# A change to a kernel

A Trainium2 kernel in raw Bass for eight cores. Each change is traced through the code before it is run; then its result is given, and at the end why.

## The inputs

From the reference program:

~~~python
kernel_name = 'mk_seq_postln_d2_jaxref_r8_5086c0'
~~~

The reference program's inputs, by name, type and shape, before any split over the cores:

~~~text
L0_attn_x: float32 [16, 256, 128]
L0_attn_log_A: float32 [128, 32]
L0_attn_B_w: float32 [32, 128]
L0_attn_B_b: float32 [32]
L0_attn_C_w: float32 [32, 128]
L0_attn_C_b: float32 [32]
L0_attn_D_skip: float32 [128]
L0_attn_dt_w: float32 [128, 128]
L0_attn_dt_b: float32 [128]
L0_ffn_w_freq_real: float32 [128, 128]
L0_ffn_w_freq_imag: float32 [128, 128]
L0_ffn_bias: float32 [128]
L1_attn_xk: float32 [4, 128, 128]
L1_attn_xv: float32 [4, 128, 128]
L1_attn_time_decay: float32 [128, 1]
L1_attn_time_first: float32 [128, 1]
L1_attn_time_mix_k: float32 [1, 1, 128]
L1_attn_time_mix_v: float32 [1, 1, 128]
L1_attn_time_mix_r: float32 [1, 1, 128]
L1_attn_Wk: float32 [128, 128]
L1_attn_Wv: float32 [128, 128]
L1_attn_Wr: float32 [128, 128]
L1_attn_Wo: float32 [128, 128]
L1_ffn_w_gate: float32 [352, 128]
L1_ffn_w_up: float32 [352, 128]
L1_ffn_w_down: float32 [128, 352]
~~~

## The kernel

This version passes the check below. Parts that the changes do not touch are left out, as marked.

~~~python
from contextlib import ExitStack
import numpy as np
import concourse.bass as bass
from concourse import mybir
F32 = mybir.dt.float32
BF16 = mybir.dt.bfloat16
I32 = mybir.dt.int32
ALU = mybir.AluOpType
ACT = mybir.ActivationFunctionType
AX = mybir.AxisListType
CORES = 8
P = 128
BATCH, SEQ = 16, 256
NSEQ = BATCH // CORES
T = NSEQ * SEQ
NT = T // P
TPS = SEQ // P
NST = 32
DL = P // NST
NG = P // DL
QD = P // 32
FF = 352
FCH = [(0, 128), (128, 128), (256, 96)]
NFT = len(FCH)
QB = 16
WGU = 2 * NFT * P
WQN = WGU + FF
LN_EPS = 1e-5
K_CLAMP, K_EPS = 60.0, 1e-8
EXP_MASK = 0x7F800000
X_STEPS = 9
LEAD = 3
HALF_DOWN = 1.0 - 2.0 ** -24
MAGIC = 1.5 * 2.0 ** 22
(V_DTB, V_BB, V_CB, V_D, V_DECAY, V_FIRST, V_MK, V_MV, V_MR, V_BIAS, V_LOGA) = range(11)
NV = V_LOGA + NG
F_DT = NV
F_ID4 = F_DT + P
F_S0 = F_ID4 + 32
F_BC = F_S0 + QD * DL
F_X = F_BC + 2 * NST
F_RED = F_X + T
F_ID = F_RED + 60
F_END = F_ID + P
F_SECOND = F_X + SEQ
(W_FR, W_FI, W_COS, W_SIN, W_NSIN, W_K, W_V, W_R, W_O, W_CEN, W_G) = range(11)
NW = W_CEN + 1
(C_LAM0, C_FIRST, C_LAM, C_EPS, C_D1, C_1MK, C_1MV, C_1MR) = range(8)
NGL = NG // QD
NF, NM = 2, 6
NB, NH = 4, 8
ITEMS = [((g, g + 1), s) for s in range(NSEQ) for g in range(0, NG, 2)]
NI = len(ITEMS)
N0 = NI // NSEQ
BATCHES = [[i, i + 1] for i in range(0, NI, 2)]
BATCH_OF = [b for b, items in enumerate(BATCHES) for _ in items]
B0 = BATCH_OF[N0 - 1] + 1
RED_LAG = 5
VEC_READS = (NI - 1,)
READ_COUNT = [sum(j not in VEC_READS for j in range(i + 1)) for i in range(NI)]
READ_COUNT_V = [sum(j in VEC_READS for j in range(i + 1)) for i in range(NI)]
DT_BANK, U_BANK = (0, 1), (2, 3, 4)
Y_BANK = (5, 6)
NU_BANK = len(U_BANK)
Z_BANK, B_BC, C_BC = 1, 7, 4
PREP_BANK = 7
UNITS = [(0, 0, TPS)] + [(1, t, 1) for t in range(TPS)]
NU = len(UNITS)
TILES_TO = [s * TPS + t0 + n for s, t0, n in UNITS]
UNIT_OF = [u for u, (_, _, n) in enumerate(UNITS) for _ in range(n)]
A_BANK, B_BANK = (7, 0, 2), (4, 1, 3)
V_BANK, V_COL = (Y_BANK[0], A_BANK[1], A_BANK[2]), (0, SEQ, SEQ)
G_BANK, UP_BANK = (7, 4, 0, 2), (5, 6, 1, 3)
def build(nc, first_in, mats, wq_in, out):
    with ExitStack() as ctx:
        def sb(name, shape, dt=F32):
            return ctx.enter_context(nc.sbuf_tensor(name, shape, dt))
        def sem(name):
            return ctx.enter_context(nc.semaphore(name))
        def sems(name, n=NU):
            return [sem(f"{name}{i}") for i in range(n)]
        first = sb("first", [P, F_END])
        vec, w_dt, id4, w_bc = first[:, 0:NV], first[:, F_DT:F_DT + P], first[:, F_ID4:F_S0], first[:, F_BC:F_X]
        id_first = first[:, F_S0:F_BC]
        xt, red, ident = first[:, F_X:F_RED], first[:, F_RED:F_ID], first[:, F_ID:F_END]
        bc_rep = sb("bc_rep", [P, 2, DL, NST])
        mat = sb("mat", [P, NW + 1, P])
        wq = sb("wq", [P, WQN])
        idle = sb("idle", [P, T], BF16)
        cst = sb("cst", [P, 8])
        asc = sb("asc", [P, NG])
        zeros = sb("zeros", [P, SEQ])
        lam_row = sb("lam_row", [P, SEQ])
        nhalf = sb("nhalf", [P, TPS])
        diag = sb("diag", [P, P])
# ... lines 96 to 104 left out
        wmix = sb("wmix", [P, 6, P])
        wgT = sb("wgT", [P, FF])
        wuT = sb("wuT", [P, FF])
        wdT = sb("wdT", [P, len(FCH), P])
        wn = sb("wn", [P, WQN])
        wp = sb("wp", [P, WQN])
# ... lines 111 to 125 left out
        def both(name, shape, dt=F32):
            return [sb(f"{name}{s}", shape, dt) for s in range(NSEQ)]
# ... lines 128 to 134 left out
        x2T = both("x2T", [P, SEQ + 1])
        kc = both("kc", [P, SEQ])
        kce = both("kce", [P, SEQ])
        kv = both("kv", [P, SEQ])
        kve = both("kve", [P, SEQ])
        sk = both("sk", [P, SEQ + 1])
# ... lines 141 to 155 left out
        def tiles(name, shape, dt=F32):
            return [sb(f"{name}{t}", shape, dt) for t in range(NT)]
# ... lines 158 to 163 left out
        hri = tiles("hri", [P, FF // QB])
        hqT = tiles("hqT", [P, len(FCH) * P])
        ss4 = tiles("ss4", [P, 1])
        ve4 = tiles("ve4", [P, 1])
        rs4 = tiles("rs4", [P, 1])
        yo = tiles("yo", [P, P])
        bank = [ctx.enter_context(nc.psum_tensor(f"bank{i}", [P, T], F32)) for i in range(8)]
# ... lines 171 to 183 left out
        red_ok = sem("batch_reduced")
        y_sb = sem("y_out"); l1_mm = sem("centred_product")
        sq1 = sem("norm1_squares"); rs1 = sem("norm1_rstd"); zc_ok = sem("fourier_rows")
        sq2 = sem("norm2_squares"); rs2 = sem("norm2_rstd"); x2_ok = sem("x2_rows")
        x2_tr = sem("x2_transposed"); x2T_ok = sem("x2_transposed_out")
        k_mm = sem("key_product"); v_mm = sem("value_product"); r_mm = sem("gate_product")
        k_min = sem("key_clamped"); kc_ok = sem("key_exp"); kce_ok = sem("key_first")
        kv_ok = sem("key_value"); kve_ok = sem("key_value_first"); sk_ok = sem("key_scan")
        skv_ok = sem("key_value_scan"); wk_ok = sem("denominator"); wkv_ok = sem("numerator")
        rec_ok = sem("denominator_inverse"); th_ok = sem("gate_tanh"); o1_ok = sem("gated_numerator")
        oT_ok = sem("time_mix"); z3_mm = sem("time_mix_rows")
        sq3 = sem("norm3_squares"); rs3 = sem("norm3_rstd"); x3_ok = sem("x3_rows")
        xq_v = sems("x_quant_vector"); xq_tr = sem("x_quant_transposed"); xqT_ok = sem("x_quant_out")
        gu_mm = sems("gate_up", NT); hg_ok = sems("silu", NT); h_v = sems("h_quant_vector", NT)
# ... lines 198 to 200 left out
        def blocks(a):
            return a.rearrange("p (b e) -> p b e", e=QB)
        def spread(s):
            return s.unsqueeze(2).to_broadcast([P, s.shape[1], QB])
        def seqs(a):
            return a.rearrange("p (s t) -> p s t", s=NSEQ)
        def tile(a, i):
            return a[:, i * P:(i + 1) * P]
        def cols(u):
            _, t0, n = UNITS[u]
            return slice(t0 * P, (t0 + n) * P)
        def tiles_of(u):
            _, t0, n = UNITS[u]
            return range(t0, t0 + n)
        def seq_cols(s):
            return slice(s * SEQ, (s + 1) * SEQ)
        def slots(a, i):
            return a[:, seq_cols(ITEMS[i][1])].unsqueeze(1).to_broadcast([P, 2, SEQ])
# ... lines 219 to 221 left out
        def _(sp):
            sp.dma_start(first[:, 0:F_SECOND], first_in[:, 0:F_SECOND]).then_inc(s_first, 16)
            sp.dma_start(first[:, F_SECOND:], first_in[:, F_SECOND:]).then_inc(s_second, 16)
            sp.dma_start(wq[:, :], wq_in).then_inc(s_wq, 16)
            sp.dma_start(mat[:, W_FR:NW, :], mats[:, W_FR:NW, :]).then_inc(s_late, 16)
            for s in range(NSEQ):
                for j, (dt_done, u_done, n) in enumerate(((hi_dt, hi_u, 1), (hi_dt, hi_u, 2), (lo_dt, lo_u, 2))):
                    sp.wait_ge(dt_done, 2 * s + n)
                    sp.wait_ge(u_done, 2 * s + n)
# ... lines 231 to 238 left out
        def _(pool):
# ... lines 240 to 252 left out
            def lowest(s):
                c = seq_cols(s)
                for k, (hi, lo) in enumerate(((hi_dt, lo_dt), (hi_u, lo_u))):
                    pool.wait_ge(hi, 2 * s + 2)
                    pool.wait_ge(lo, 2 * s + 1)
                    nc.gpsimd.tensor_tensor(part[:, k, 2, c], rest[:, k, c], part[:, k, 1, c], ALU.subtract).then_inc(lo, 1)
            lowest(0)
            pool.wait_ge(c_ok, 1)
            def second_rest():
                c = seq_cols(1)
                for k, (whole, hi, lo) in enumerate(((dtt, hi_dt, lo_dt), (uu, hi_u, lo_u))):
                    pool.wait_ge(hi, 3)
                    nc.gpsimd.tensor_tensor(rest[:, k, c], whole[:, c], part[:, k, 0, c], ALU.subtract).then_inc(lo, 1)
# ... lines 266 to 273 left out
            def read(i):
                if i == N0:
                    pool.wait_ge(c_ok, 2)
                pool.wait_ge(state_ok, i + 1)
                if i >= NH:
                    pool.wait_ge(red_ok, BATCH_OF[i - NH] + 1)
                nc.gpsimd.tensor_tensor(seqs(pp[i % NH][:, :]), seqs(hh[i % NH][:, :]), slots(crep, i),
                                        ALU.mult).then_inc(read_g, 1)
            def rsqrt(i, u, squares, done):
                s, t0, n = UNITS[u]
                w = slice(t0, t0 + n)
                pool.wait_ge(squares, TILES_TO[u])
                nc.gpsimd.tensor_scalar(ve[s][:, i, w], ss[s][:, i, w], 1.0 / P, LN_EPS, ALU.mult, ALU.add).then_inc(done, 1)
                pool.wait_ge(done, 2 * u + 1)
                nc.gpsimd.tensor_tensor(rstd[s][:, i, w], ve[s][:, i, w], nhalf[:, w], ALU.pow).then_inc(done, 1)
            def numerator(u):
                s, c = UNITS[u][0], cols(u)
                pool.wait_ge(kve_ok, u + 1)
                pool.wait_ge(skv_ok, u + 1)
                nc.gpsimd.tensor_tensor(wkv[s][:, c], kve[s][:, c], skv[s][:, c], ALU.add).then_inc(wkv_ok, 1)
            def gated(u):
                s, c = UNITS[u][0], cols(u)
                pool.wait_ge(wkv_ok, u + 1)
                pool.wait_ge(th_ok, 2 * u + 2)
                nc.gpsimd.tensor_tensor(o1[s][:, c], th[s][:, c], wkv[s][:, c], ALU.mult).then_inc(o1_ok, 1)
            def normalise_h(t):
                pool.wait_ge(h_v[t], 4)
                nc.gpsimd.tensor_tensor(blocks(hn[t][:, :]), blocks(hv[t][:, :]), spread(hri[t][:, :]),
                                        ALU.mult).then_inc(h_g[t], 1)
            def requantise_h(t):
                pool.wait_ge(h_v[t], 7)
                nc.gpsimd.tensor_tensor(hn[t][:, :], hn[t][:, :], hp[t][:, :], ALU.subtract).then_inc(h_g[t], 1)
                pool.wait_ge(h_g[t], 2)
                nc.gpsimd.tensor_tensor(blocks(hv[t][:, :]), blocks(hn[t][:, :]), spread(hsc[t][:, :]),
                                        ALU.mult).then_inc(h_g[t], 1)
            def back_on_scales(begin, end):
                c, b = slice(begin, end), slice(begin // QB, end // QB)
                pool.wait_ge(w_steps, 6)
                nc.gpsimd.tensor_tensor(wn[:, c], wn[:, c], wp[:, c], ALU.subtract).then_inc(w_pool, 1)
                pool.wait_ge(w_pool, 4 if begin else 2)
                nc.gpsimd.tensor_tensor(blocks(wq[:, c]), blocks(wn[:, c]), spread(wsc[:, b]), ALU.mult).then_inc(w_pool, 1)
            def rsqrt4(t):
                pool.wait_ge(sq4[t], 1)
                nc.gpsimd.tensor_scalar(ve4[t][:, :], ss4[t][:, :], 1.0 / P, LN_EPS, ALU.mult, ALU.add).then_inc(rs4_ok[t], 1)
                pool.wait_ge(rs4_ok[t], 1)
                nc.gpsimd.tensor_tensor(rs4[t][:, :], ve4[t][:, :], nhalf[:, 0:1], ALU.pow).then_inc(rs4_ok[t], 1)
            for i in range(NI):
                if i not in VEC_READS:
                    read(i)
                if i == 3:
                    second_dt_u()
                if i == 5:
                    second_rest()
                if i == 7:
                    lowest(1)
                if i == 10:
                    pool.wait_ge(w_steps, 3)
                    nc.gpsimd.tensor_tensor(blocks(wn[:, :]), blocks(wq[:, :]), spread(wri[:, :]), ALU.mult).then_inc(w_pool, 1)
                if i == N0 + 4:
                    rsqrt(0, 0, sq1, rs1)
                if i == N0 + 6:
                    rsqrt(1, 0, sq2, rs2)
            numerator(0)
            gated(0)
            rsqrt(0, 1, sq1, rs1)
            rsqrt(0, 2, sq1, rs1)
            rsqrt(1, 1, sq2, rs2)
            rsqrt(2, 0, sq3, rs3)
            rsqrt(1, 2, sq2, rs2)
            back_on_scales(0, WGU)
            numerator(1)
            gated(1)
            numerator(2)
            gated(2)
            rsqrt(2, 1, sq3, rs3)
            rsqrt(2, 2, sq3, rs3)
            back_on_scales(WGU, WQN)
            normalise_h(0)
            normalise_h(1)
            requantise_h(0)
            requantise_h(1)
            normalise_h(2)
            normalise_h(3)
            requantise_h(2)
            for t in range(NT):
                rsqrt4(t)
        @block.scalar
        def _(act):
            def step(ins, name):
                prepared[name] = len(prepared) + 1
                ins.then_inc(a_prep, 1)
            nc.scalar.preload_act_table_set("natural_log_exp_and_others")
# ... lines 366 to 379 left out
            def decay(i):
                act.wait_ge(dt_sp, i + 1)
                if i >= NB:
                    act.wait_ge(state_ok, i - NB + 1)
                a, dt = seqs(av[i % NB][:, :]), seqs(bank[DT_BANK[i % 2]][:, :])
                for k, g in enumerate(ITEMS[i][0]):
                    ins = nc.scalar.activation(a[:, k, 1:SEQ], dt[:, k, 1:SEQ], ACT.Exp, scale=asc[:, g:g + 1])
                ins.then_inc(decay_ok, 1)
            def split_high(s):
                c = seq_cols(s)
                act.wait_ge(dt_ok, s + 1)
                nc.scalar.activation(part[:, 0, 0, c], dtt[:, c], ACT.Copy).then_inc(hi_dt, 1)
                act.wait_ge(u_ok, s + 1)
                nc.scalar.activation(part[:, 1, 0, c], uu[:, c], ACT.Copy).then_inc(hi_u, 1)
            def split_middle(s):
                c = seq_cols(s)
                act.wait_ge(lo_dt, 2 * s + 1)
                nc.scalar.activation(part[:, 0, 1, c], rest[:, 0, c], ACT.Copy).then_inc(hi_dt, 1)
                act.wait_ge(lo_u, 2 * s + 1)
                nc.scalar.activation(part[:, 1, 1, c], rest[:, 1, c], ACT.Copy).then_inc(hi_u, 1)
            def first_c():
                act.wait_ge(c_mm, 1)
                nc.scalar.activation(crep[:, seq_cols(0)], bank[C_BC][:, 0:SEQ], ACT.Identity,
                                     bias=vec[:, V_CB:V_CB + 1]).then_inc(c_ok, 1)
            def second_b_c():
                c = seq_cols(1)
                act.wait_ge(c_mm, 2)
                nc.scalar.activation(brep[:, c], bank[PREP_BANK][:, 0:SEQ], ACT.Identity,
                                     bias=vec[:, V_BB:V_BB + 1]).then_inc(b_ok, 1)
                nc.scalar.activation(crep[:, c], bank[PREP_BANK][:, SEQ:T], ACT.Identity,
                                     bias=vec[:, V_CB:V_CB + 1]).then_inc(c_ok, 1)
# ... lines 411 to 432 left out
                    act.wait_ge(p_prep, 1)
                    step(nc.scalar.activation(pq[:, :, :], bank[PREP_BANK][:, 0:2 * P].rearrange("p (a b) -> p a b", b=P),
                                              ACT.Copy, scale=1.0 / P), 'pq')
                if g == 13:
                    act.wait_ge(p_prep, 2)
                    step(nc.scalar.activation(mfftT[:, :], bank[PREP_BANK][:, 0:P], ACT.Copy), 'mfftT')
                if g == 15:
                    act.wait_ge(p_prep, 3)
                    step(nc.scalar.activation(mfftC[:, :], bank[PREP_BANK][:, 0:P], ACT.Copy), 'mfftC')
                if g == 17:
                    act.wait_ge(p_prep, 4)
                    step(nc.scalar.activation(mat[:, W_G, :], bank[PREP_BANK][:, 0:P], ACT.Copy), 'G')
                    step(nc.scalar.activation(cb_rep[:, :], bank[PREP_BANK][:, P:2 * P], ACT.Copy), 'cb')
                    step(nc.scalar.activation(woc[:, :], bank[PREP_BANK][:, 2 * P:3 * P], ACT.Copy, scale=0.5), 'woc')
                if 9 <= g < 12:
                    i = g - 9
                    if i == 0:
                        act.wait_ge(s_late, 16)
                    step(nc.scalar.activation(wmix[:, 2 * i, :], mat[:, W_K + i, :], ACT.Copy,
                                              scale=vec[:, V_MK + i:V_MK + i + 1]), f'mix {2 * i}')
                    step(nc.scalar.activation(wmix[:, 2 * i + 1, :], mat[:, W_K + i, :], ACT.Copy,
                                              scale=cst[:, C_1MK + i:C_1MK + i + 1]), f'mix {2 * i + 1}')
            def gate_up_weights():
                for o, b, name, n in ((wgT, UP_BANK[0], 'wgT', 5), (wuT, G_BANK[0], 'wuT', 6)):
                    act.wait_ge(p_prep, n)
                    step(nc.scalar.activation(o[:, :], bank[b][:, 0:FF], ACT.Copy), name)
            def down_weights():
                act.wait_ge(p_prep, 7)
                for j, (_, n) in enumerate(FCH):
                    step(nc.scalar.activation(wdT[0:n, j, :], bank[A_BANK[1]][0:n, j * P:(j + 1) * P], ACT.Copy), f'wdT {j}')
            def y_out(u):
                s, c = UNITS[u][0], cols(u)
                act.wait_ge(red_ok, (B0, len(BATCHES))[s])
                nc.scalar.activation(yT[s][:, c], bank[Y_BANK[s]][:, c], ACT.Copy).then_inc(y_sb, 1)
            def squares(i, u, src, done):
                s = UNITS[u][0]
                for k, t in enumerate(tiles_of(u)):
                    nc.scalar.activation(squared[:, i, s, t, :], src(k, t), ACT.Square,
                                         accum_out=ss[s][:, i, t:t + 1]).then_inc(done, 1)
            def squares1(u):
                act.wait_ge(l1_mm, u + 1)
                squares(0, u, lambda k, t: bank[A_BANK[u]][:, 2 * k * P:(2 * k + 1) * P], sq1)
            def squares2(u):
                act.wait_ge(zc_ok, TILES_TO[u])
                squares(1, u, lambda k, t: zc[UNITS[u][0]][:, t, :], sq2)
            def x2_rows(u):
                s = UNITS[u][0]
                act.wait_ge(rs2, 2 * u + 2)
                for t in tiles_of(u):
                    nc.scalar.activation(x2[s][:, t, :], zc[s][:, t, :], ACT.Copy, scale=rstd[s][:, 1, t:t + 1]).then_inc(x2_ok, 1)
            def x2_out(u):
                s, c = UNITS[u][0], cols(u)
                act.wait_ge(x2_tr, u + 1)
                nc.scalar.activation(x2T[s][:, c.start + 1:c.stop + 1], bank[A_BANK[u]][:, 0:c.stop - c.start],
                                     ACT.Copy).then_inc(x2T_ok, 1)
            def key(u):
                s, c = UNITS[u][0], cols(u)
                act.wait_ge(k_min, u + 1)
                nc.scalar.activation(kc[s][:, c], kc[s][:, c], ACT.Exp).then_inc(kc_ok, 1)
                act.wait_ge(kc_ok, u + 1)
                nc.scalar.activation(kce[s][:, c], kc[s][:, c], ACT.Identity, bias=cst[:, C_EPS:C_EPS + 1],
                                     scale=cst[:, C_FIRST:C_FIRST + 1]).then_inc(kce_ok, 1)
            def gate(u):
                s, c = UNITS[u][0], cols(u)
                act.wait_ge(r_mm, u + 1)
                nc.scalar.activation(th[s][:, c], bank[B_BANK[u]][:, 0:c.stop - c.start], ACT.Tanh, scale=0.5).then_inc(th_ok, 1)
                act.wait_ge(th_ok, 2 * u + 1)
                nc.scalar.activation(th[s][:, c], th[s][:, c], ACT.Identity, bias=1.0).then_inc(th_ok, 1)
            def key_value_first(u):
                s, c = UNITS[u][0], cols(u)
                act.wait_ge(kv_ok, u + 1)
                nc.scalar.activation(kve[s][:, c], kv[s][:, c], ACT.Copy, scale=cst[:, C_FIRST:C_FIRST + 1]).then_inc(kve_ok, 1)
            def squares3(u):
                act.wait_ge(z3_mm, u + 1)
                squares(2, u, lambda k, t: tile(bank[A_BANK[u]][:, :], k), sq3)
            def x3_rows(u):
                s = UNITS[u][0]
                act.wait_ge(rs3, 2 * u + 2)
                for k, t in enumerate(tiles_of(u)):
                    nc.scalar.activation(tile(x3[s][:, :], t), tile(bank[A_BANK[u]][:, :], k), ACT.Copy,
                                         scale=rstd[s][:, 2, t:t + 1]).then_inc(x3_ok, 1)
            def xq_out(u):
                s, c = UNITS[u][0], cols(u)
                act.wait_ge(xq_tr, u + 1)
                nc.scalar.activation(xqT[s][:, c], bank[B_BANK[u]][:, SEQ:SEQ + c.stop - c.start], ACT.Copy).then_inc(xqT_ok, 1)
            def silu(t):
                act.wait_ge(gu_mm[t], 1)
                nc.scalar.activation(hg[t][:, :], bank[G_BANK[t]][:, 0:FF], ACT.Silu).then_inc(hg_ok[t], 1)
            def h_out(t):
                act.wait_ge(h_tr[t], 1)
                nc.scalar.activation(hqT[t][:, 0:2 * P], bank[UP_BANK[t]][:, 0:2 * P], ACT.Copy).then_inc(hqT_ok[t], 1)
                nc.scalar.activation(hqT[t][0:96, 2 * P:3 * P], bank[UP_BANK[t]][0:96, 2 * P:3 * P], ACT.Copy).then_inc(hqT_ok[t], 1)
            def squares4(t):
                s, i = divmod(t, TPS)
                act.wait_ge(z4_mm[t], 1)
                nc.scalar.activation(squared[:, 3, s, i, :], bank[G_BANK[t]][:, 0:P], ACT.Square,
                                     accum_out=ss4[t][:, :]).then_inc(sq4[t], 1)
            def out_rows(t):
                act.wait_ge(rs4_ok[t], 2)
                nc.scalar.activation(yo[t][:, :], bank[G_BANK[t]][:, 0:P], ACT.Copy, scale=rs4[t][:, :]).then_inc(yo_ok[t], 1)
            split_high(0)
            act.wait_ge(a_prep, prepared['A'])
            for i in range(NI):
                decay(i)
                if i == 0:
                    split_middle(0)
                    first_c()
                if i == 7:
                    split_high(1)
                if i == 9:
                    split_middle(1)
                if i == N0 - 2:
                    nc.scalar.preload_act_table_set("exp_and_others")
                prep(i)
                if i == N0 + 4:
                    y_out(0)
                if i == N0 + 5:
                    squares1(0)
                if i == N0 + 9:
                    squares2(0)
                if i == N0 + 10:
                    x2_rows(0)
            x2_out(0)
            key(0)
            key_value_first(0)
            y_out(1)
            y_out(2)
            gate(0)
            squares1(1)
            squares1(2)
            squares2(1)
            squares3(0)
            squares2(2)
            x2_rows(1)
            x3_rows(0)
            x2_out(1)
            x2_rows(2)
            x2_out(2)
            key(1)
            key_value_first(1)
            gate(1)
            key(2)
            key_value_first(2)
            gate(2)
            squares3(1)
            gate_up_weights()
            x3_rows(1)
            squares3(2)
            xq_out(0)
            x3_rows(2)
            nc.scalar.preload_act_table_set("silu_and_others")
            silu(0)
            silu(1)
            xq_out(1)
            down_weights()
            silu(2)
            xq_out(2)
            silu(3)
            h_out(0)
            h_out(1)
            squares4(0)
            squares4(1)
            h_out(2)
            h_out(3)
            out_rows(0)
# ... lines 598 to 603 left out
        def _(dve):
# ... lines 605 to 609 left out
            def positive(s):
                c = seq_cols(s)
                dve.wait_ge(sp_abs, 3 * s + 1)
                nc.vector.tensor_scalar(pos[:, c], bank[PREP_BANK if s else Z_BANK][:, 0:SEQ], vec[:, V_DTB:V_DTB + 1], 0.0,
                                        ALU.add, ALU.max).then_inc(sp_pos, 1)
            def first_b():
                c = seq_cols(0)
                dve.wait_ge(b_mm, 1)
                nc.vector.tensor_scalar(brep[:, c], bank[B_BC][:, 0:SEQ], vec[:, V_BB:V_BB + 1], None,
                                        ALU.add).then_inc(b_ok, 1)
            def first_rest(k, whole, hi, lo):
                c = seq_cols(0)
                dve.wait_ge(hi, 1)
                nc.vector.tensor_tensor(rest[:, k, c], whole[:, c], part[:, k, 0, c], ALU.subtract).then_inc(lo, 1)
            def selectors_by_part():
                dve.wait_ge(s_second, 16)
                for j in range((NM - NF) // 2):
                    nc.vector.tensor_copy(selp[:, j, :, :, :], ident.rearrange("p (q d) -> p q d", q=QD)
                                          [:, :, DL * (j + 1):DL * (j + 2)].unsqueeze(3)
                                          .to_broadcast([P, QD, DL, NST])).then_inc(selp_v, 1)
            def first_dt_u():
                c = seq_cols(0)
                dve.wait_ge(sp_pos, 1)
                dve.wait_ge(sp_abs, 3)
                nc.vector.tensor_tensor(dtt[:, c], pos[:, c], neg[:, c], ALU.add).then_inc(dt_ok, 1)
                dve.wait_ge(dt_ok, 1)
                nc.vector.tensor_tensor(uu[:, c], dtt[:, c], xt[:, c], ALU.mult).then_inc(u_ok, 1)
            def weight_scales():
                dve.wait_ge(s_wq, 16)
                nc.vector.tensor_reduce(wam[:, :], blocks(wq[:, :]), AX.X, ALU.max,
                                        apply_absolute_value=True).then_inc(w_steps, 1)
                dve.wait_ge(w_steps, 1)
                nc.vector.tensor_scalar(wsc[:, :], wam[:, :], 1.0 / 6.0, 1e-12, ALU.mult, ALU.max).then_inc(w_steps, 1)
                dve.wait_ge(w_steps, 2)
                nc.vector.reciprocal(wri[:, :], wsc[:, :]).then_inc(w_steps, 1)
# ... lines 645 to 658 left out
            def scan(i):
                dve.wait_ge(drive_ok, i + 1)
                dve.wait_ge(decay_ok, i + 1)
                if i >= NH:
                    dve.wait_ge(read_g, READ_COUNT[i - NH])
                nc.vector.tensor_tensor_scan(hh[i % NH][:, :], av[i % NB][:, :], bank[U_BANK[i % NU_BANK]][:, :], 0.0,
                                             ALU.mult, ALU.add).then_inc(state_ok, 1)
            def read(i):
                dve.wait_ge(state_ok, i + 1)
                dve.wait_ge(c_ok, 1 if i < N0 else 2)
                if i >= NH:
                    dve.wait_ge(red_ok, BATCH_OF[i - NH] + 1)
                nc.vector.tensor_tensor(seqs(pp[i % NH][:, :]), seqs(hh[i % NH][:, :]), slots(crep, i),
                                        ALU.mult).then_inc(read_v, 1)
            def rounded_weights(step):
                if step == 0:
                    dve.wait_ge(w_pool, 1)
                    nc.vector.tensor_single_scalar(wp[:, :].bitcast(I32), wn[:, :].bitcast(I32), EXP_MASK,
                                                   ALU.bitwise_and).then_inc(w_steps, 1)
                if step == 1:
                    dve.wait_ge(w_steps, 4)
                    nc.vector.tensor_scalar(wp[:, :], wp[:, :], 1.0, MAGIC, ALU.max, ALU.mult).then_inc(w_steps, 1)
                if step == 2:
                    dve.wait_ge(w_steps, 5)
                    nc.vector.scalar_tensor_tensor(wn[:, :], wn[:, :], HALF_DOWN, wp[:, :], ALU.mult,
                                                   ALU.add).then_inc(w_steps, 1)
            def fourier_rows(u):
                s = UNITS[u][0]
                dve.wait_ge(rs1, 2 * u + 2)
                for k, t in enumerate(tiles_of(u)):
                    nc.vector.scalar_tensor_tensor(zc[s][:, t, :], bank[A_BANK[u]][:, (2 * k + 1) * P:(2 * k + 2) * P],
                                                   rstd[s][:, 0, t:t + 1], cb_rep[:, :], ALU.mult, ALU.add).then_inc(zc_ok, 1)
            def clamp(u):
                s, c = UNITS[u][0], cols(u)
                dve.wait_ge(k_mm, u + 1)
                nc.vector.tensor_scalar(kc[s][:, c], bank[A_BANK[u]][:, 0:c.stop - c.start], K_CLAMP, None,
                                        ALU.min).then_inc(k_min, 1)
            def decayed_sum(u, total, values, done):
                s, c = UNITS[u][0], cols(u)
                start = 0.0
                if c.start:
                    dve.wait_ge(done, u)
                    start = total[s][:, c.start:c.start + 1]
                nc.vector.tensor_tensor_scan(total[s][:, c.start + 1:c.stop + 1], lam_row[:, c], values[s][:, c], start,
                                             ALU.mult, ALU.add).then_inc(done, 1)
            def key_scan(u):
                dve.wait_ge(kc_ok, u + 1)
                decayed_sum(u, sk, kc, sk_ok)
            def key_value(u):
                s, c = UNITS[u][0], cols(u)
                dve.wait_ge(kc_ok, u + 1)
                dve.wait_ge(v_mm, u + 1)
                nc.vector.tensor_tensor(kv[s][:, c], kc[s][:, c], bank[V_BANK[u]][:, V_COL[u]:V_COL[u] + c.stop - c.start],
                                        ALU.mult).then_inc(kv_ok, 1)
            def key_value_scan(u):
                dve.wait_ge(kv_ok, u + 1)
                decayed_sum(u, skv, kv, skv_ok)
            def denominator(u):
                s, c = UNITS[u][0], cols(u)
                dve.wait_ge(kce_ok, u + 1)
                dve.wait_ge(sk_ok, u + 1)
                nc.vector.tensor_tensor(wk[s][:, c], kce[s][:, c], sk[s][:, c], ALU.add).then_inc(wk_ok, 1)
            def inverse(u):
                s, c = UNITS[u][0], cols(u)
                dve.wait_ge(wk_ok, u + 1)
                nc.vector.reciprocal(rec[s][:, c], wk[s][:, c]).then_inc(rec_ok, 1)
            def time_mix(u):
                s, c = UNITS[u][0], cols(u)
                dve.wait_ge(rec_ok, u + 1)
                dve.wait_ge(o1_ok, u + 1)
                nc.vector.tensor_tensor(oT[s][:, c], o1[s][:, c], rec[s][:, c], ALU.mult).then_inc(oT_ok, 1)
            def quantise_x(u, begin, end):
                s, c = UNITS[u][0], cols(u)
                b = slice(c.start // QB, c.stop // QB)
                for step in range(begin, end):
                    if step == 0:
                        dve.wait_ge(x3_ok, TILES_TO[u])
                    else:
                        dve.wait_ge(xq_v[u], step)
                    if step == 0:
                        ins = nc.vector.tensor_reduce(xam[s][:, b], blocks(x3[s][:, c]), AX.X, ALU.max,
                                                      apply_absolute_value=True)
                    if step == 1:
                        ins = nc.vector.tensor_scalar(xsc[s][:, b], xam[s][:, b], 1.0 / 6.0, 1e-12, ALU.mult, ALU.max)
                    if step == 2:
                        ins = nc.vector.reciprocal(xri[s][:, b], xsc[s][:, b])
                    if step == 3:
                        ins = nc.vector.tensor_tensor(blocks(xn[s][:, c]), blocks(x3[s][:, c]), spread(xri[s][:, b]), ALU.mult)
                    if step == 4:
                        ins = nc.vector.tensor_single_scalar(xp[s][:, c].bitcast(I32), xn[s][:, c].bitcast(I32), EXP_MASK,
                                                             ALU.bitwise_and)
                    if step == 5:
                        ins = nc.vector.tensor_scalar(xp[s][:, c], xp[s][:, c], 1.0, MAGIC, ALU.max, ALU.mult)
                    if step == 6:
                        ins = nc.vector.scalar_tensor_tensor(xn[s][:, c], xn[s][:, c], HALF_DOWN, xp[s][:, c], ALU.mult, ALU.add)
                    if step == 7:
                        ins = nc.vector.tensor_tensor(xn[s][:, c], xn[s][:, c], xp[s][:, c], ALU.subtract)
                    if step == 8:
                        ins = nc.vector.tensor_tensor(blocks(xq[s][:, c]), blocks(xn[s][:, c]), spread(xsc[s][:, b]), ALU.mult)
                    ins.then_inc(xq_v[u], 1)
            def hidden(t, begin, end):
                for step in range(begin, end):
                    if step == 0:
                        dve.wait_ge(hg_ok[t], 1)
                        ins = nc.vector.tensor_tensor(hv[t][:, :], hg[t][:, :], bank[UP_BANK[t]][:, 0:FF], ALU.mult)
                    else:
                        dve.wait_ge(h_v[t], step)
# ... lines 766 to 785 left out
                    ins.then_inc(h_v[t], 1)
            def regrid_h(t):
                dve.wait_ge(h_v[t], 7)
                nc.vector.tensor_tensor(hn[t][:, :], hn[t][:, :], hp[t][:, :], ALU.subtract).then_inc(h_g[t], 1)
            def rescale_h(t):
                dve.wait_ge(h_g[t], 2)
                nc.vector.tensor_tensor(blocks(hv[t][:, :]), blocks(hn[t][:, :]), spread(hsc[t][:, :]),
                                        ALU.mult).then_inc(h_g[t], 1)
            dve.wait_ge(g_prep, 2 + 3 * NSEQ + NB)
            drive(0)
            scan(0)
            drive(1)
            for i in range(1, NI):
                if i + 1 < NI:
                    drive(i + 1)
                scan(i)
                if i - 1 in VEC_READS:
                    read(i - 1)
                if i == 3:
                    positive(1)
                if i == 5:
                    weight_scales()
                if i == NI - 1:
                    clamp(0)
                    if i in VEC_READS:
                        read(i)
                if i == N0 + 6:
                    fourier_rows(0)
            key_scan(0)
            key_value(0)
            denominator(0)
            key_value_scan(0)
            inverse(0)
            rounded_weights(0)
            time_mix(0)
            fourier_rows(1)
            rounded_weights(1)
            fourier_rows(2)
            rounded_weights(2)
            quantise_x(0, 0, 4)
            clamp(1)
            quantise_x(0, 4, 6)
            key_scan(1)
            key_value(1)
            denominator(1)
            clamp(2)
            key_value_scan(1)
            inverse(1)
            key_value(2)
            key_scan(2)
            key_value_scan(2)
            denominator(2)
            time_mix(1)
            inverse(2)
            time_mix(2)
            quantise_x(0, 6, X_STEPS)
            for step in range(X_STEPS + LEAD):
                if step < X_STEPS:
                    quantise_x(1, step, step + 1)
                else:
                    hidden(0, step - X_STEPS, step - X_STEPS + 1)
                if step >= LEAD:
                    quantise_x(2, step - LEAD, step - LEAD + 1)
            hidden(0, LEAD, 4)
            hidden(1, 0, 4)
            round_h(0, 0, 3)
            round_h(1, 0, 3)
            hidden(2, 0, 4)
            hidden(3, 0, 4)
            round_h(2, 0, 3)
            round_h(3, 0, 3)
            regrid_h(3)
            rescale_h(3)
        @block.tensor
        def _(pe):
            def mm(o, lhsT, rhs, start=True, stop=True, **kw):
                return nc.tensor.matmul(o, lhsT, rhs, start=start, stop=stop, **kw)
            pe.wait_ge(idle_ok, 1)
            for _ in range(14):
                mm(bank[Y_BANK[0]][:, 0:SEQ], idle[:, 0:P], idle[:, 0:SEQ])
            pe.wait_ge(s_first, 16)
            mm(bank[Z_BANK][:, 0:SEQ], w_dt, xt[:, seq_cols(0)]).then_inc(z_mm, 1)
# ... lines 868 to 871 left out
            for _ in range(2):
                mm(bank[Y_BANK[0]][:, :], idle[:, 0:P], idle[:, :])
            def spread_to(o, i, src, each, stacked):
                groups, s = ITEMS[i]
                c = seq_cols(s)
                for k, g in enumerate(groups):
                    gl, q = divmod(g, QD)
                    to = o[:, k * SEQ:(k + 1) * SEQ]
# ... lines 880 to 913 left out
            def skip():
                pe.wait_ge(a_prep, prepared['diag'])
                pe.wait_ge(s_second, 16)
                for s in range(NSEQ):
                    mm(bank[Y_BANK[s]][:, 0:SEQ], diag[:, :], xt[:, s * SEQ:(s + 1) * SEQ], True, False,
                       skip_group_check=True)
            def reduce_batch(b):
                last = BATCHES[b][-1]
                if b == 0:
                    pe.wait_ge(s_second, 16)
                pe.wait_ge(read_g, READ_COUNT[last])
                if READ_COUNT_V[last]:
                    pe.wait_ge(read_v, READ_COUNT_V[last])
                for i in BATCHES[b]:
                    groups, s = ITEMS[i]
                    for k, g in enumerate(groups):
                        gl, q = divmod(g, QD)
                        ins = mm(bank[Y_BANK[s]][32 * q:32 * q + 32, 0:SEQ], red[:, 28 - 4 * gl:60 - 4 * gl],
                                 pp[i % NH][:, k * SEQ:(k + 1) * SEQ], False, gl == NGL - 1, skip_group_check=True)
                ins.then_inc(red_ok, 1)
            def second_dt():
                pe.wait_ge(s_second, 16)
                pe.wait_ge(b_ok, 1)
                mm(bank[PREP_BANK][:, 0:SEQ], w_dt, xt[:, seq_cols(1)]).then_inc(z_mm, 1)
            def second_b_c():
                pe.wait_ge(sp_abs, 4)
                pe.wait_ge(sp_pos, 2)
                mm(bank[PREP_BANK][:, 0:SEQ], w_b, xt[:, seq_cols(1)]).then_inc(b_mm, 1)
                mm(bank[PREP_BANK][:, SEQ:T], w_c, xt[:, seq_cols(1)]).then_inc(c_mm, 1)
            def weights(o, parts, by=ident):
                for at, n, src, m in parts:
                    ins = mm(o[0:n, at:at + m], src, by[0:m, 0:m])
                ins.then_inc(p_prep, 1)
# ... lines 947 to 951 left out
                    second_b_c()
                if g == 10:
                    pe.wait_ge(s_late, 16)
                    pe.wait_ge(c_ok, 2)
                    mm(o[:, 0:P], mat[:, W_FR, :], mat[:, W_COS, :], True, False)
                    mm(o[:, 0:P], mat[:, W_FI, :], mat[:, W_SIN, :], False, True)
                    mm(o[:, P:2 * P], mat[:, W_FI, :], mat[:, W_COS, :], True, False)
                    mm(o[:, P:2 * P], mat[:, W_FR, :], mat[:, W_NSIN, :], False, True).then_inc(p_prep, 1)
                if g == 12:
                    pe.wait_ge(a_prep, prepared['pq'])
                    mm(o[:, 0:P], mat[:, W_COS, :], pq[:, 0, :], True, False)
                    mm(o[:, 0:P], mat[:, W_NSIN, :], pq[:, 1, :], False, False)
                    mm(o[:, 0:P], ident, ident, False, True).then_inc(p_prep, 1)
                if g == 14:
                    pe.wait_ge(a_prep, prepared['mfftT'])
                    mm(o[:, 0:P], mfftT[:, :], mat[:, W_CEN, :]).then_inc(p_prep, 1)
                if g == 16:
                    pe.wait_ge(a_prep, prepared['mfftC'])
                    mm(o[:, 0:P], mat[:, W_CEN, :], mfftC[:, :])
                    mm(o[:, P:2 * P], biasb[:, :], mat[:, W_CEN, :])
                    mm(o[:, 2 * P:3 * P], mat[:, W_O, :], mat[:, W_CEN, :]).then_inc(p_prep, 1)
            def gate_up_transposes():
                pe.wait_ge(w_pool, 3)
                pe.wait_ge(x3_ok, TILES_TO[0])
                weights(bank[UP_BANK[0]], [(f, P, wq[0:n, j * P:(j + 1) * P], n) for j, (f, n) in enumerate(FCH)])
                weights(bank[G_BANK[0]], [(f, P, wq[0:n, (NFT + j) * P:(NFT + j + 1) * P], n) for j, (f, n) in enumerate(FCH)])
            def down_transposes():
                pe.wait_ge(w_pool, 5)
                pe.wait_ge(x3_ok, TILES_TO[1])
                weights(bank[A_BANK[1]], [(j * P, n, wq[:, WGU + f:WGU + f + n], P) for j, (f, n) in enumerate(FCH)],
                        mat[:, W_CEN, :])
            def centred(u):
                s = UNITS[u][0]
                pe.wait_ge(y_sb, u + 1)
                if u == 0:
                    pe.wait_ge(a_prep, prepared['woc'])
                for k, t in enumerate(tiles_of(u)):
                    ins = mm(bank[A_BANK[u]][:, 2 * k * P:(2 * k + 2) * P], tile(yT[s][:, :], t),
                             mat[:, W_CEN:W_G + 1, :].rearrange("p a d -> p (a d)"))
                ins.then_inc(l1_mm, 1)
            def x2_transpose(u):
                s = UNITS[u][0]
                pe.wait_ge(x2_ok, TILES_TO[u])
                for k, t in enumerate(tiles_of(u)):
                    ins = nc.tensor.transpose(tile(bank[A_BANK[u]][:, :], k), x2[s][:, t, :], ident)
                ins.then_inc(x2_tr, 1)
            def product(i, o, u, done):
                s, c = UNITS[u][0], cols(u)
                mm(o, wmix[:, 2 * i, :], x2T[s][:, c.start + 1:c.stop + 1], True, False)
                mm(o, wmix[:, 2 * i + 1, :], x2T[s][:, c], False, True).then_inc(done, 1)
            def value_product(u):
                c = cols(u)
                pe.wait_ge(x2T_ok, u + 1)
                product(1, bank[V_BANK[u]][:, V_COL[u]:V_COL[u] + c.stop - c.start], u, v_mm)
            def key_product(u):
                c = cols(u)
                pe.wait_ge(x2T_ok, u + 1)
                product(0, bank[A_BANK[u]][:, 0:c.stop - c.start], u, k_mm)
            def gate_product(u):
                c = cols(u)
                product(2, bank[B_BANK[u]][:, 0:c.stop - c.start], u, r_mm)
            def keep_warm(n, b):
                for _ in range(n):
                    mm(bank[b][:, :], idle[:, 0:P], idle[:, :])
            def time_mix_rows(u):
                s = UNITS[u][0]
                pe.wait_ge(kv_ok, u + 1)
                for k, t in enumerate(tiles_of(u)):
                    o = tile(bank[A_BANK[u]][:, :], k)
                    mm(o, x2T[s][:, 1 + t * P:1 + (t + 1) * P], mat[:, W_CEN, :], True, False)
                    if k == 0:
                        pe.wait_ge(oT_ok, u + 1)
                    ins = mm(o, tile(oT[s][:, :], t), woc[:, :], False, True)
                ins.then_inc(z3_mm, 1)
            def xq_transpose(u):
                s = UNITS[u][0]
                pe.wait_ge(xq_v[u], X_STEPS)
                for k, t in enumerate(tiles_of(u)):
                    ins = nc.tensor.transpose(bank[B_BANK[u]][:, SEQ + k * P:SEQ + (k + 1) * P], tile(xq[s][:, :], t), ident)
                ins.then_inc(xq_tr, 1)
            def gate_up(t):
                s, i = divmod(t, TPS)
                pe.wait_ge(xqT_ok, UNIT_OF[t] + 1)
                pe.wait_ge(a_prep, prepared['wuT'] if t < TPS else len(prepared))
                mm(bank[G_BANK[t]][:, 0:FF], tile(xqT[s][:, :], i), wgT[:, :])
                mm(bank[UP_BANK[t]][:, 0:FF], tile(xqT[s][:, :], i), wuT[:, :]).then_inc(gu_mm[t], 1)
            def h_transpose(t):
                pe.wait_ge(h_g[t], 3)
                for j, (f, n) in enumerate(FCH):
                    ins = nc.tensor.transpose(bank[UP_BANK[t]][0:n, j * P:(j + 1) * P], hv[t][:, f:f + n], ident)
                ins.then_inc(h_tr[t], 1)
            def down(t):
                s, i = divmod(t, TPS)
                o = bank[G_BANK[t]][:, 0:P]
                pe.wait_ge(hg_ok[t], 1)
                mm(o, ident, tile(x3[s][:, :], i), True, False)
                pe.wait_ge(hqT_ok[t], 2)
                for j, (f, n) in enumerate(FCH):
                    ins = mm(o, hqT[t][0:n, j * P:(j + 1) * P], wdT[0:n, j, :], False, j == len(FCH) - 1)
                ins.then_inc(z4_mm[t], 1)
            summed = 0
            for i in range(NI):
                spread_item(i)
                if i == 3:
                    skip()
                prep(i)
                while summed < len(BATCHES) and BATCHES[summed][-1] + RED_LAG <= i:
                    reduce_batch(summed)
                    summed += 1
                if i == N0 + 5:
                    pe.wait_ge(a_prep, prepared['woc'])
                    centred(0)
            x2_transpose(0)
            key_product(0)
            value_product(0)
            for b in range(summed, len(BATCHES)):
                reduce_batch(b)
            gate_product(0)
            centred(1)
            centred(2)
            keep_warm(4, Y_BANK[1])
            time_mix_rows(0)
            keep_warm(5, Y_BANK[1])
            x2_transpose(1)
            keep_warm(1, Y_BANK[1])
            value_product(1)
            key_product(1)
            x2_transpose(2)
            gate_product(1)
            value_product(2)
            key_product(2)
            gate_product(2)
            gate_up_transposes()
            keep_warm(3, Y_BANK[1])
            time_mix_rows(1)
            time_mix_rows(2)
            xq_transpose(0)
            gate_up(0)
            gate_up(1)
            xq_transpose(1)
            down_transposes()
            gate_up(2)
            xq_transpose(2)
            gate_up(3)
            pe.wait_ge(h_v[0], 1)
            keep_warm(6, UP_BANK[0])
            h_transpose(0)
            pe.wait_ge(h_v[1], 1)
            keep_warm(5, UP_BANK[1])
            h_transpose(1)
            down(0)
            down(1)
            keep_warm(5, UP_BANK[0])
            h_transpose(2)
            keep_warm(2, UP_BANK[0])
            h_transpose(3)
            down(2)
            down(3)
def constants():
# ... lines 1111 to 1117 left out
    id4 = np.tile(np.eye(32, dtype=np.float32), (QD, 1))
# ... lines 1119 to 1121 left out
def layout(v):
# ... lines 1123 to 1125 left out
    rep = lambda n: np.tile(a(n).reshape(-1, 1), (DL, 1))
# ... lines 1127 to 1133 left out
    mats = np.stack([slots[i] for i in range(NW)], axis=1)
    wq = np.zeros((P, WQN), np.float32)
    for i, n in enumerate(("L1_ffn_w_gate", "L1_ffn_w_up")):
        for j, (f, m) in enumerate(FCH):
            wq[0:m, (i * NFT + j) * P:(i * NFT + j + 1) * P] = a(n)[f:f + m]
    wq[:, WGU:] = a("L1_ffn_w_down")
    head = np.concatenate([vecs, a("L0_attn_dt_w").T, id4,
                           ident.reshape(P, QD, P // QD)[:, :, 0:DL].reshape(P, QD * DL), a("L0_attn_B_w").T, a("L0_attn_C_w").T], axis=1)
    return {"mats": mats, "wq": wq}, head, np.concatenate([red, ident], axis=1)
def kernel(**inputs):
    import concourse.bacc as bacc
# ... lines 1145 to 1150 left out
    ins = {n: nc.dram_tensor(n, v.shape, mybir.dt.from_np(v.dtype), kind="ExternalInput").ap() for n, v in maps[0].items()}
    out = nc.dram_tensor("out_rows", (T, P), F32, kind="ExternalOutput").ap()
# ... lines 1153 to 1156 left out
~~~

## The check

Each version is built for the chip and then run in the instruction-level simulator with its race detector on. The run must end, and the outputs must be finite and agree with the reference within bounds. A version can fail by a data race, a semaphore race, a deadlock, NaN or inf, wrong values, a read of memory that it has not written, or a refusal by the build. The simulator fills memory that was never written with NaN and refuses most reads of bytes that still belong to an earlier tile.

## Change 1, to the kernel above

~~~diff
--- before.py
+++ after.py
@@ -52,7 +52,7 @@
 ITEMS = [((g, g + 1), s) for s in range(NSEQ) for g in range(0, NG, 2)]
 NI = len(ITEMS)
 N0 = NI // NSEQ
-BATCHES = [[i, i + 1] for i in range(0, NI, 2)]
+BATCHES = [[i, i + 1] for i in range(0, NI - 2, 2)] + [[NI - 2], [NI - 1]]
 BATCH_OF = [b for b, items in enumerate(BATCHES) for _ in items]
 B0 = BATCH_OF[N0 - 1] + 1
 RED_LAG = 5
@@ -69,7 +69,7 @@
 TILES_TO = [s * TPS + t0 + n for s, t0, n in UNITS]
 UNIT_OF = [u for u, (_, _, n) in enumerate(UNITS) for _ in range(n)]
 A_BANK, B_BANK = (7, 0, 2), (4, 1, 3)
-V_BANK, V_COL = (Y_BANK[0], A_BANK[1], A_BANK[2]), (0, SEQ, SEQ)
+V_BANK, WARM_BANK = (Y_BANK[0], Y_BANK[1], Y_BANK[0]), 1
 G_BANK, UP_BANK = (7, 4, 0, 2), (5, 6, 1, 3)
 def build(nc, first_in, mats, wq_in, out):
     with ExitStack() as ctx:
@@ -333,13 +333,13 @@
                     rsqrt(0, 0, sq1, rs1)
                 if i == N0 + 6:
                     rsqrt(1, 0, sq2, rs2)
-            numerator(0)
-            gated(0)
             rsqrt(0, 1, sq1, rs1)
             rsqrt(0, 2, sq1, rs1)
+            numerator(0)
             rsqrt(1, 1, sq2, rs2)
+            gated(0)
+            rsqrt(1, 2, sq2, rs2)
             rsqrt(2, 0, sq3, rs3)
-            rsqrt(1, 2, sq2, rs2)
             back_on_scales(0, WGU)
             numerator(1)
             gated(1)
@@ -453,7 +453,7 @@
                     step(nc.scalar.activation(wmix[:, 2 * i + 1, :], mat[:, W_K + i, :], ACT.Copy,
                                               scale=cst[:, C_1MK + i:C_1MK + i + 1]), f'mix {2 * i + 1}')
             def gate_up_weights():
-                for o, b, name, n in ((wgT, UP_BANK[0], 'wgT', 5), (wuT, G_BANK[0], 'wuT', 6)):
+                for o, b, name, n in ((wgT, UP_BANK[1], 'wgT', 5), (wuT, G_BANK[0], 'wuT', 6)):
                     act.wait_ge(p_prep, n)
                     step(nc.scalar.activation(o[:, :], bank[b][:, 0:FF], ACT.Copy), name)
             def down_weights():
@@ -553,24 +553,24 @@
                 if i == N0 + 10:
                     x2_rows(0)
             x2_out(0)
-            key(0)
-            key_value_first(0)
             y_out(1)
             y_out(2)
-            gate(0)
+            key(0)
             squares1(1)
             squares1(2)
+            key_value_first(0)
+            gate(0)
             squares2(1)
-            squares3(0)
             squares2(2)
             x2_rows(1)
-            x3_rows(0)
             x2_out(1)
             x2_rows(2)
             x2_out(2)
             key(1)
+            squares3(0)
             key_value_first(1)
             gate(1)
+            x3_rows(0)
             key(2)
             key_value_first(2)
             gate(2)
@@ -708,7 +708,7 @@
                 s, c = UNITS[u][0], cols(u)
                 dve.wait_ge(kc_ok, u + 1)
                 dve.wait_ge(v_mm, u + 1)
-                nc.vector.tensor_tensor(kv[s][:, c], kc[s][:, c], bank[V_BANK[u]][:, V_COL[u]:V_COL[u] + c.stop - c.start],
+                nc.vector.tensor_tensor(kv[s][:, c], kc[s][:, c], bank[V_BANK[u]][:, 0:c.stop - c.start],
                                         ALU.mult).then_inc(kv_ok, 1)
             def key_value_scan(u):
                 dve.wait_ge(kv_ok, u + 1)
@@ -806,25 +806,23 @@
                 if i == 5:
                     weight_scales()
                 if i == NI - 1:
-                    clamp(0)
                     if i in VEC_READS:
                         read(i)
+                    clamp(0)
                 if i == N0 + 6:
                     fourier_rows(0)
+            rounded_weights(0)
+            rounded_weights(1)
             key_scan(0)
             key_value(0)
             denominator(0)
             key_value_scan(0)
+            fourier_rows(1)
+            fourier_rows(2)
             inverse(0)
-            rounded_weights(0)
+            rounded_weights(2)
             time_mix(0)
-            fourier_rows(1)
-            rounded_weights(1)
-            fourier_rows(2)
-            rounded_weights(2)
-            quantise_x(0, 0, 4)
             clamp(1)
-            quantise_x(0, 4, 6)
             key_scan(1)
             key_value(1)
             denominator(1)
@@ -837,8 +835,9 @@
             denominator(2)
             time_mix(1)
             inverse(2)
+            quantise_x(0, 0, 4)
             time_mix(2)
-            quantise_x(0, 6, X_STEPS)
+            quantise_x(0, 4, X_STEPS)
             for step in range(X_STEPS + LEAD):
                 if step < X_STEPS:
                     quantise_x(1, step, step + 1)
@@ -972,8 +971,9 @@
                     mm(o[:, 2 * P:3 * P], mat[:, W_O, :], mat[:, W_CEN, :]).then_inc(p_prep, 1)
             def gate_up_transposes():
                 pe.wait_ge(w_pool, 3)
+                pe.wait_ge(kv_ok, 2)
+                weights(bank[UP_BANK[1]], [(f, P, wq[0:n, j * P:(j + 1) * P], n) for j, (f, n) in enumerate(FCH)])
                 pe.wait_ge(x3_ok, TILES_TO[0])
-                weights(bank[UP_BANK[0]], [(f, P, wq[0:n, j * P:(j + 1) * P], n) for j, (f, n) in enumerate(FCH)])
                 weights(bank[G_BANK[0]], [(f, P, wq[0:n, (NFT + j) * P:(NFT + j + 1) * P], n) for j, (f, n) in enumerate(FCH)])
             def down_transposes():
                 pe.wait_ge(w_pool, 5)
@@ -1002,7 +1002,11 @@
             def value_product(u):
                 c = cols(u)
                 pe.wait_ge(x2T_ok, u + 1)
-                product(1, bank[V_BANK[u]][:, V_COL[u]:V_COL[u] + c.stop - c.start], u, v_mm)
+                if u == 1:
+                    pe.wait_ge(y_sb, NU)
+                if u == 2:
+                    pe.wait_ge(kv_ok, 1)
+                product(1, bank[V_BANK[u]][:, 0:c.stop - c.start], u, v_mm)
             def key_product(u):
                 c = cols(u)
                 pe.wait_ge(x2T_ok, u + 1)
@@ -1064,25 +1068,25 @@
             x2_transpose(0)
             key_product(0)
             value_product(0)
-            for b in range(summed, len(BATCHES)):
+            for b in range(summed, len(BATCHES) - 1):
                 reduce_batch(b)
             gate_product(0)
+            reduce_batch(len(BATCHES) - 1)
             centred(1)
             centred(2)
-            keep_warm(4, Y_BANK[1])
-            time_mix_rows(0)
-            keep_warm(5, Y_BANK[1])
+            keep_warm(10, WARM_BANK)
             x2_transpose(1)
-            keep_warm(1, Y_BANK[1])
+            key_product(1)
             value_product(1)
-            key_product(1)
             x2_transpose(2)
+            key_product(2)
             gate_product(1)
             value_product(2)
-            key_product(2)
+            time_mix_rows(0)
             gate_product(2)
             gate_up_transposes()
-            keep_warm(3, Y_BANK[1])
+            pe.wait_ge(kv_ok, NU)
+            keep_warm(3, V_BANK[2])
             time_mix_rows(1)
             time_mix_rows(2)
             xq_transpose(0)
~~~

### Trace

1. Hunks in order.
 - `BATCHES` becomes 15 pairs plus `[30]` and `[31]`; it feeds `BATCH_OF`, `B0`, `red_ok`.
 - `V_BANK` becomes banks (5, 6, 5), `V_COL` goes, and `WARM_BANK` = 1 is new.
 - Pool tail: `numerator(0)`, `gated(0)` and the `rsqrt` calls are reordered (`rs1`, `rs2`, `rs3`).
 - `gate_up_weights` reads `wgT` from bank 6 instead of 5.
 - Scalar tail: `y_out(1..2)`, `key(0)`, `gate(0)`, `squares3(0)`, `x3_rows(0)` move.
 - `key_value` reads column 0 of the new V bank.
 - Vector: `read(31)` precedes `clamp(0)`; `rounded_weights`, `fourier_rows`, `quantise_x(0, ...)` move.
 - `gate_up_transposes` gains a `kv_ok` wait and bank 6; its `x3_ok` wait moves down.
 - `value_product` gains `y_sb` and `kv_ok` waits.
 - PE tail: the last batch follows `gate_product(0)`; warm matmuls, products and `time_mix_rows(0)` move.

2. Batch counts. NG = 32, so NI = 32 and N0 = 16. Batch 0 is [0, 1], batch 7 is [14, 15], batch 14 is [28, 29], batches 15 and 16 are single. `B0` = 8 as before, and `len(BATCHES)` = 17. In the loop, `BATCHES[summed][-1] + RED_LAG <= i` at i = 31 admits last items up to 26, hence batches 0 to 12 (last 25). The tail issues 13, 14, 15, then 16, totalling 17 increments. `y_out(1)` waits `red_ok` 17, which is met exactly after the final reduction.

3. Does each reduction still wait on its products? Batch 15 waits `READ_COUNT[30]` = 31, all of Pool's reads. Batch 16 waits `read_g` 31 and `READ_COUNT_V[31]` = 1. `read(31)` writes `pp` slot 7, last used by item 23, and waits `red_ok` >= `BATCH_OF[23] + 1` = 12; batch 11 is issued at i = 28. No cycle there. Items 30 and 31 hold groups 28 to 31, all gl = 7, so the stop flags still fall on the last products.

4. Does `gate_product(0)` overwrite bank 4 while a scan reads it? It now comes before the `read_v` wait. Bank 4 is `U_BANK[2]`, used by items 2, 5, ..., 29. Batch 15's `read_g` 31 includes `read(30)`, which waits `state_ok` 31, so scans 0 to 30 are complete. Item 31 is in bank 31 % 3 = 1, namely bank 3. The wait `pe.wait_ge(read_g, READ_COUNT[last])` covers it.

5. Banks 0, 2 and 1 after the batches. `centred(1)` waits `y_sb` 2, incremented on the scalar queue after all decays; that queue is strict FIFO by the Trainium skill's PSUM page. Thus bank 0's item 30 and bank 1's item 31 have been read. Scan 30 of bank 2 lies behind `red_ok` 17. The ten warm matmuls into bank 1 follow `centred(2)`, so item 31's decay is done; the next user of bank 1 is `gate_product(1)`, again on PE, where matmuls complete in program order.

6. New value banks. Unit 0 uses bank 5 after `x2T_ok` 1, behind `y_out(0)`. Unit 1 writes columns 0:128 of bank 6, the bank that `y_out(1)` and `y_out(2)` read; `pe.wait_ge(y_sb, NU)` waits 3, both reads done. Unit 2 rewrites bank 5 columns 0:128 while `key_value(0)` might be reading 0:256; `pe.wait_ge(kv_ok, 1)` orders them. The reader's slice `0:c.stop - c.start` matches the product's output in all three units, and `v_mm` still counts units in order.

7. Bank 6 again: `gate_up_transposes` writes `UP_BANK[1]` columns 0:352. Could `key_value(1)` still be reading? `pe.wait_ge(kv_ok, 2)` closes that. The scalar copy waits `p_prep` 5 and reads bank 6, the same bank. `gate_up(1)` later writes bank 6 and waits `prepared['wuT']`, which follows `wgT` on the same counter. Bank 7 is written only after `x3_ok` 2, so `squares3(0)` and `x3_rows(0)` are finished. `p_prep` remains 5, 6, 7.

8. Bank 5 warm matmuls: `pe.wait_ge(kv_ok, NU)` waits for `key_value(2)`, the last reader, before `keep_warm(3, V_BANK[2])`. `gate_up(0)` writes bank 5 afterwards on the same queue.

9. Bank 0 and 2 chains. `x2_transpose(1)` waits `x2_ok` 3, which needs `rs2` 4, `sq2` 3 and `zc_ok` 3; `fourier_rows(1)` waited `rs1` 4 and so `sq1` 3. Both readers of `centred(1)` are complete. `key_product(1)` waits `x2T_ok` 2, after `x2_out(1)`. `time_mix_rows(1)` waits `kv_ok` 2; `key_value(1)` needs `kc_ok` 2 and hence `clamp(1)`. Unit 2 follows the same pattern with 4, 6, 3. `time_mix_rows(0)` overwrites bank 7 after `kv_ok` 1, behind `clamp(0)`.

10. Is there a cycle through the first half of the tail? PE: products 0, batch 16, which needs `read(31)`, now ahead of `clamp(0)`. Scalar: `y_out(1)`, `y_out(2)`, then `key(0)` on `k_min` 1 from `clamp(0)`, then `squares1(1)` on `l1_mm` 2. Pool: `rsqrt(0, 1)` and `rsqrt(0, 2)` get `sq1` 3 and 4. Vector has `rounded_weights(0)` and `(1)` on `w_pool` 1 and `w_steps` 4, both early, then `key_value(0)` and `key_value_scan(0)`, then `fourier_rows(1)` on `rs1` 4. `numerator(0)` needs `kve_ok` 1 and `skv_ok` 1, neither behind the later Pool calls.

11. Second half. `gated(0)` sits after `rsqrt(1, 1)`, which needs `sq2` 3 from `squares2(1)`, from `fourier_rows(1)`; that precedes `time_mix(0)`, the user of `o1_ok` 1. `gate(0)` precedes `squares2(1)`. Then `rsqrt(1, 2)` gives `rs2` 6, `x2_out(2)`, `key_product(2)`. `time_mix_rows(0)` gets `oT_ok` 1. `key(1)` gets `k_min` 2 from `clamp(1)`, after `time_mix(0)`. `squares3(0)` follows, then `rsqrt(2, 0)`.

12. Remainder: `back_on_scales` needs `w_steps` 6, given by `rounded_weights(2)` before `time_mix(0)`. `gated(1)` needs `gate(1)`, whose `r_mm` 2 was issued before `value_product(2)`. `clamp(2)` needs `k_mm` 3, present. `quantise_x(0, 0, 4)` needs `x3_ok` 2, issued before `key(2)`, and `key(2)` does not need it. `time_mix(2)` needs `gated(2)`, on `gate(2)`, on `r_mm` 3, issued before `gate_up_transposes`. Every wait points to something issued earlier in a consistent order.

13. Semaphore order: `rs1`, `rs2`, `rs3` each keep units 0, 1, 2, so `2 * u + 1` is met by its own first increment. `kv_ok` and `y_sb` each have one incrementing engine.

14. Gate banks and late banks: `gate_product(2)` writes bank 3 behind `y_sb` 3, past scan 31. `xq_transpose(1)` writes bank 1 columns 256:384 after `xq_v[1]` 9, itself behind `x3_rows(1)`, which follows `gate(1)` on the scalar queue.

15. Left-out lines (`prep`, `drive`, `spread_item`) are not altered; their uses of `V_COL`, if any, are not printed, while both printed uses were replaced.

16. Weighing: no fault found. The riskiest new access is `value_product(2)` into bank 5 over unit 0's values, closed by `pe.wait_ge(kv_ok, 1)`; next is bank 6 for `wgT`, closed by `pe.wait_ge(kv_ok, 2)`. The arithmetic is unchanged, so the forecast is a pass.

Verdict before the run: it passes the check (chance of passing: 92 in 100).

### Result

The version passed the check. It also gave the right result on a Trainium2 chip.

## Why change 1 passed

A near version failed with a data race:

~~~text
PsumBankConflict: PSUM bank conflict (core 0): PE WRITE(bank5) and the earlier DVE READ(bank5) both use PSUM bank 5, partitions 0-31, and nothing orders them: the earlier instruction is DVE instruction #102 and engine PE is only synchronized with DVE instructions through #97.
Prior Instruction I-920 : DVE TensorTensor wait:S[value_product]>=3 out=[dt.float32@kv1_set+128:[[256, 128], [1, 128]]] in=[dt.float32@kc1_set+128:[[256, 128], [1, 128]], dt.float32@bank5_set:[[512, 128], [1, 128]]] op=AluOpType.mult  update:S[key_value]++1
[cut]
~~~

From that version to this one:

~~~diff
--- before.py
+++ after.py
@@ -454,5 +454,5 @@
                                               scale=cst[:, C_1MK + i:C_1MK + i + 1]), f'mix {2 * i + 1}')
             def gate_up_weights():
-                for o, b, name, n in ((wgT, UP_BANK[0], 'wgT', 5), (wuT, G_BANK[0], 'wuT', 6)):
+                for o, b, name, n in ((wgT, UP_BANK[1], 'wgT', 5), (wuT, G_BANK[0], 'wuT', 6)):
                     act.wait_ge(p_prep, n)
                     step(nc.scalar.activation(o[:, :], bank[b][:, 0:FF], ACT.Copy), name)
@@ -972,6 +972,7 @@
             def gate_up_transposes():
                 pe.wait_ge(w_pool, 3)
+                pe.wait_ge(kv_ok, 2)
+                weights(bank[UP_BANK[1]], [(f, P, wq[0:n, j * P:(j + 1) * P], n) for j, (f, n) in enumerate(FCH)])
                 pe.wait_ge(x3_ok, TILES_TO[0])
-                weights(bank[UP_BANK[0]], [(f, P, wq[0:n, j * P:(j + 1) * P], n) for j, (f, n) in enumerate(FCH)])
                 weights(bank[G_BANK[0]], [(f, P, wq[0:n, (NFT + j) * P:(NFT + j + 1) * P], n) for j, (f, n) in enumerate(FCH)])
             def down_transposes():
@@ -1085,6 +1086,6 @@
             gate_product(2)
             gate_up_transposes()
-            pe.wait_ge(kv_ok, 2)
-            keep_warm(3, V_BANK[1])
+            pe.wait_ge(kv_ok, NU)
+            keep_warm(3, V_BANK[2])
             time_mix_rows(1)
             time_mix_rows(2)
~~~

The easiest place to break is bank 5. `V_BANK[2]` is `Y_BANK[0]`, so `key_value(2)` reads its unit 2 values from bank 5, and that bank is also `UP_BANK[0]`.

In the near version `gate_up_transposes` wrote `bank[UP_BANK[0]]` after only `w_pool` 3 and `x3_ok` 2. The message shows the DVE read of bank 5 into `kv1_set+128`, which is `key_value(2)`, at #102, with PE synchronized only through #97. Counting back over `inverse(1)`, `key_value_scan(1)`, `clamp(2)` and `denominator(1)`, #97 is `key_value(1)`. That fits `x3_ok` 2, because `x3_rows(0)` follows `key_value_first(1)`, which waits `kv_ok` 2. The PE instruction is not printed, but between `value_product(2)` and `xq_transpose(0)`, which waits `xq_v[0]` 9 and so comes after `key_value(2)`, the `wgT` transposes are the only PE writes to bank 5.

The passing version transposes into `UP_BANK[1]`, bank 6, whose last reader `key_value(1)` is covered by `pe.wait_ge(kv_ok, 2)`. Its next bank 5 write, `keep_warm(3, V_BANK[2])`, follows `pe.wait_ge(kv_ok, NU)`, which covers #102; `gate_up(0)` comes later on PE.

The deciding rule, in the Trainium skill's PSUM page and in the message, is that two engines' accesses to one bank and quadrant must be ordered. The unmodified kernel wrote `UP_BANK[0]` too, but its unit 2 values lay in bank 2.

The trace in hindsight. The forecast was right. Steps 6 to 8 decided it: unit 2's values lie in bank 5, the `wgT` transposes lie in bank 6 behind `kv_ok` 2, and the warm matmuls in bank 5 wait `kv_ok` 3, past the last reader. The near run confirms that this last read is the one at risk. Step 15 rests on left-out lines (`prep`, `drive`, `spread_item`) for any further use of `V_COL`; the pass settles that doubt for this build.

To carry over. When a product moves to another PSUM bank, list every later write to that bank on TensorE and check that its wait covers the moved reader's last unit. A wait that reaches only an earlier unit, as `x3_ok` 2 did here, leaves the later read unordered.
